# A change to a kernel

A Trainium2 kernel in Tile for eight cores. Each change is traced through the code before it is run; then its result is given, and at the end why.

## The reference

~~~python
import numpy as np
import jax
import jax.numpy as jnp
def _softmax(x, axis=-1):
    return jax.nn.softmax(x, axis=axis)
def _gelu(x):
    return jax.nn.gelu(x, approximate=True)
def _silu(x):
    return jax.nn.silu(x)
def _sigmoid(x):
    return jax.nn.sigmoid(x)
def _layernorm(x, axis=-1, eps=1e-05):
    m = jnp.mean(x, axis=axis, keepdims=True)
    v = jnp.var(x, axis=axis, keepdims=True)
    return (x - m) / jnp.sqrt(v + eps)
def _scatter_add(tgt, idx, src, axis=0):
    return tgt.at[idx].add(src)
def _segment_sum(src, seg, n):
    return jax.ops.segment_sum(src, seg, n)
kernel_name = 'mk_seq_preln_d1_jaxref_r8_adc419'
def setup_float32(seed: int=0):
    np.random.seed(seed)
    _w = jnp.asarray
    def _L0_attn_setup():
        import jax, jax.numpy as jnp
        import numpy as np
        key = jax.random.key(0)
        B, L, d_model, d_state, expand = (2, 256, 128, 16, 2)
        d_inner = expand * d_model
        ks = jax.random.split(key, 8)
        s = lambda k, shape, scale: jax.random.normal(k, shape, dtype=jnp.float32) * scale
        x = s(ks[0], (B, L, d_model), 1.0)
        W_in = s(ks[1], (d_model, 2 * d_inner), 0.02)
        W_delta = s(ks[2], (d_inner, d_inner), 0.02)
        b_delta = s(ks[3], (d_inner,), 0.02)
        W_B = s(ks[4], (d_inner, d_state), 0.02)
        W_C = s(ks[5], (d_inner, d_state), 0.02)
        A_log = jnp.log(jnp.broadcast_to(jnp.arange(1, d_state + 1, dtype=jnp.float32), (d_inner, d_state)))
        D_param = jnp.ones((d_inner,), dtype=jnp.float32)
        W_out = s(ks[6], (d_inner, d_model), 0.02)
        return dict(x=x, W_in=W_in, W_delta=W_delta, b_delta=b_delta, W_B=W_B, W_C=W_C, A_log=A_log, D_param=D_param, W_out=W_out)
    _L0_attn_in = _L0_attn_setup()
    def _L0_ffn_setup():
        import jax, jax.numpy as jnp
        import numpy as np
        E, K = (8, 4)
        B, S, D = (4, 128, 128)
        H = D * 2 * 4 // 3
        def _swiglu(u, w1, w2, w3):
            h = jnp.einsum('...d,hd->...h', u, w1)
            v = jnp.einsum('...d,hd->...h', u, w2)
            return jnp.einsum('...h,dh->...d', jax.nn.sigmoid(h) * h * v, w3)
        key = jax.random.key(0)
        ks = jax.random.split(key, 9)
        std = 0.02
        return {'x': jax.random.normal(ks[0], (B, S, D), jnp.float32), 'Wg': jax.random.normal(ks[1], (E, D), jnp.float32) * std, 'routing_bias': jnp.zeros((E,), jnp.float32), 'W1': jax.random.normal(ks[2], (E, H, D), jnp.float32) * std, 'W2': jax.random.normal(ks[3], (E, H, D), jnp.float32) * std, 'W3': jax.random.normal(ks[4], (E, D, H), jnp.float32) * std, 'Ws1': jax.random.normal(ks[5], (H, D), jnp.float32) * std, 'Ws2': jax.random.normal(ks[6], (H, D), jnp.float32) * std, 'Ws3': jax.random.normal(ks[7], (D, H), jnp.float32) * std}
    _L0_ffn_in = _L0_ffn_setup()
    _d = {'L0_attn_x': _L0_attn_in['x'], 'L0_attn_W_in': _L0_attn_in['W_in'], 'L0_attn_W_delta': _L0_attn_in['W_delta'], 'L0_attn_b_delta': _L0_attn_in['b_delta'], 'L0_attn_W_B': _L0_attn_in['W_B'], 'L0_attn_W_C': _L0_attn_in['W_C'], 'L0_attn_A_log': _L0_attn_in['A_log'], 'L0_attn_D_param': _L0_attn_in['D_param'], 'L0_attn_W_out': _L0_attn_in['W_out'], 'L0_ffn_Wg': _L0_ffn_in['Wg'], 'L0_ffn_routing_bias': _L0_ffn_in['routing_bias'], 'L0_ffn_W1': _L0_ffn_in['W1'], 'L0_ffn_W2': _L0_ffn_in['W2'], 'L0_ffn_W3': _L0_ffn_in['W3'], 'L0_ffn_Ws1': _L0_ffn_in['Ws1'], 'L0_ffn_Ws2': _L0_ffn_in['Ws2'], 'L0_ffn_Ws3': _L0_ffn_in['Ws3']}
    _x0 = _d['L0_attn_x']
    _d['L0_attn_x'] = jax.random.normal(jax.random.fold_in(jax.random.key(0), 1), (32, 256, 128), dtype=_x0.dtype)
    del _x0
    return _d
def reference_float32(L0_attn_x, L0_attn_W_in, L0_attn_W_delta, L0_attn_b_delta, L0_attn_W_B, L0_attn_W_C, L0_attn_A_log, L0_attn_D_param, L0_attn_W_out, L0_ffn_Wg, L0_ffn_routing_bias, L0_ffn_W1, L0_ffn_W2, L0_ffn_W3, L0_ffn_Ws1, L0_ffn_Ws2, L0_ffn_Ws3):
    def _L0_attn_ref(x, W_in, W_delta, b_delta, W_B, W_C, A_log, D_param, W_out):
        import jax, jax.numpy as jnp
        import numpy as np
        d_inner = W_delta.shape[0]
        x_and_res = x @ W_in
        u, res = (x_and_res[..., :d_inner], x_and_res[..., d_inner:])
        u = jax.nn.silu(u)
        delta = jax.nn.softplus(u @ W_delta + b_delta)
        Bm = u @ W_B
        Cm = u @ W_C
        A = -jnp.exp(A_log)
        def step(h, inp):
            d_t, B_t, C_t, u_t = inp
            dA = jnp.exp(d_t[..., None] * A)
            h = dA * h + d_t[..., None] * B_t[:, None, :] * u_t[..., None]
            y_t = jnp.einsum('bdn,bn->bd', h, C_t)
            return (h, y_t)
        Bsz = x.shape[0]
        h0 = jnp.zeros((Bsz, d_inner, A.shape[1]), dtype=x.dtype)
        xs = (jnp.swapaxes(delta, 0, 1), jnp.swapaxes(Bm, 0, 1), jnp.swapaxes(Cm, 0, 1), jnp.swapaxes(u, 0, 1))
        _, ys = jax.lax.scan(step, h0, xs)
        y = jnp.swapaxes(ys, 0, 1) + u * D_param
        y = y * jax.nn.silu(res)
        return y @ W_out
    def _L0_ffn_ref(x, Wg, routing_bias, W1, W2, W3, Ws1, Ws2, Ws3):
        import jax, jax.numpy as jnp
        import numpy as np
        E, K = (8, 4)
        B, S, D = (4, 128, 128)
        H = D * 2 * 4 // 3
        def _swiglu(u, w1, w2, w3):
            h = jnp.einsum('...d,hd->...h', u, w1)
            v = jnp.einsum('...d,hd->...h', u, w2)
            return jnp.einsum('...h,dh->...d', jax.nn.sigmoid(h) * h * v, w3)
        gate = jnp.einsum('bsd,ed->bse', x, Wg) + routing_bias
        _, top_idx = jax.lax.top_k(gate, K)
        mask = jax.nn.one_hot(top_idx, E, dtype=gate.dtype).sum(-2)
        masked_gate = jnp.where(mask > 0, gate, -jnp.inf)
        probs = jax.nn.softmax(masked_gate, axis=-1)
        weights = probs * mask
        out = _swiglu(x, Ws1, Ws2, Ws3)
        h1 = jnp.einsum('bsd,ehd->ebsh', x, W1)
        h2 = jnp.einsum('bsd,ehd->ebsh', x, W2)
        eo = jnp.einsum('ebsh,edh->ebsd', jax.nn.sigmoid(h1) * h1 * h2, W3)
        out = out + jnp.einsum('ebsd,bse->bsd', eo, weights)
        return out
    x = L0_attn_x
    x = x + _L0_attn_ref(_layernorm(x, axis=-1), L0_attn_W_in, L0_attn_W_delta, L0_attn_b_delta, L0_attn_W_B, L0_attn_W_C, L0_attn_A_log, L0_attn_D_param, L0_attn_W_out)
    x = x + _L0_ffn_ref(_layernorm(x, axis=-1), L0_ffn_Wg, L0_ffn_routing_bias, L0_ffn_W1, L0_ffn_W2, L0_ffn_W3, L0_ffn_Ws1, L0_ffn_Ws2, L0_ffn_Ws3)
    return x
_drawn_inputs = setup_float32
def setup_float32(seed=0):
    import zlib
    import numpy as np
    out = dict(_drawn_inputs(seed))
    spreads = {'L0_attn_D_param': (1.0, 0.6), 'L0_ffn_routing_bias': (0.0, 2.0)}
    factors = {'L0_attn_W_in': 8.0,
     'L0_attn_W_delta': 8.0,
     'L0_attn_b_delta': 8.0,
     'L0_attn_W_B': 8.0,
     'L0_attn_W_C': 8.0,
     'L0_attn_A_log': 8.0,
     'L0_attn_W_out': 8.0,
     'L0_ffn_Wg': 37.81,
     'L0_ffn_W1': 35.015,
     'L0_ffn_W2': 31.429,
     'L0_ffn_W3': 31.298,
     'L0_ffn_Ws1': 39.49,
     'L0_ffn_Ws2': 38.112,
     'L0_ffn_Ws3': 35.633}
    for name, (base, spread) in spreads.items():
        noise = np.random.default_rng([zlib.crc32(name.encode()), seed]).standard_normal(out[name].shape)
        drawn = base * np.exp(spread * noise) if base else spread * noise
        out[name] = jnp.asarray(drawn.astype(out[name].dtype))
    for name, factor in factors.items():
        out[name] = (out[name] * factor).astype(out[name].dtype)
    return out
def setup_inputs():
    return {k: jnp.asarray(v).astype(jnp.bfloat16) for k, v in setup_float32(0).items()}
def reference(**inputs):
    out = reference_float32(**{k: v.astype(jnp.float32) for k, v in inputs.items()})
    return jax.tree.map(lambda v: v.astype(jnp.bfloat16), out)
~~~

## The kernel

This version passes the check below.

~~~python
from contextlib import ExitStack
from concourse import mybir
import concourse.bass as bass
from concourse.masks import make_identity
A = mybir.AluOpType
F = mybir.ActivationFunctionType
BF = mybir.dt.bfloat16
F32 = mybir.dt.float32
FR = mybir.dt.float32r
T = 256
W = 512
N = 16
H = 341
E = 8
HN = (128, 128, 85)
AXES = ("core_a", "core_b", "hbm")
def input_shard_spec():
    s = (AXES, None, None)
    return {"L0_attn_x": s, "L0_ffn_W1": s, "L0_ffn_W2": s, "L0_ffn_W3": s}
def kernel(tc, ins, outs):
    nc = tc.nc
    V, S, P, G, Q = nc.vector, nc.scalar, nc.tensor, nc.gpsimd, nc.sync
    out = outs[0][:, :, :]
    ins = {k: v[tuple(slice(None) for _ in v.shape)] for k, v in ins.items()}
    x = ins["L0_attn_x"]
    with ExitStack() as st:
        en = st.enter_context
        cst = en(tc.sbuf_pool(name="const", bufs=1))
        w1 = en(tc.sbuf_pool(name="w1", bufs=1))
        w2 = en(tc.sbuf_pool(name="w2", bufs=2))
        w3 = en(tc.sbuf_pool(name="w3", bufs=3))
        w4 = en(tc.sbuf_pool(name="w4", bufs=4))
        w6 = en(tc.sbuf_pool(name="w6", bufs=6))
        dr = en(tc.tile_pool(name="dr", bufs=1, space=bass.MemoryType.DRAM))
        pd = en(tc.psum_pool(name="pd", bufs=2))
        py = en(tc.psum_pool(name="py", bufs=1))
        ph = en(tc.psum_pool(name="ph", bufs=3))
        po = en(tc.psum_pool(name="po", bufs=1))
        en(tc.manual_schedule(engines={mybir.EngineType.Activation, mybir.EngineType.PE, mybir.EngineType.DVE, mybir.EngineType.Pool}))
        wall = cst.tile([128, 8, 9 * 128], BF, name="wall")
        every = [dr.tile([128, 8, 512], BF, name=f"every{p}") for p in range(2)]
        cc = en(tc.collective(replica_groups=[list(range(8))], shared_outs=[wall[:], every[0][:, :, :], every[1][:, :, :]], sems=3))
        x_sb = cst.tile([128, 4, 2, 128], BF, name="x_sb")
        winb = cst.tile([128, 512], BF, name="winb")
        alog = cst.tile([128, 2, N], BF, name="alog")
        wdel = cst.tile([128, 2, 256], FR, name="wdel")
        wb = cst.tile([128, 2, N], FR, name="wb")
        wc = cst.tile([128, 2, N], FR, name="wc")
        bdf = cst.tile([128, 2], F32, name="bdf")
        dpf = cst.tile([128, 2], F32, name="dpf")
        wout = cst.tile([128, 2, 128], BF, name="wout")
        wg = cst.tile([8, 128], BF, name="wg")
        rb = cst.tile([128, E], BF, name="rb")
        xv = x.rearrange("b (p c) d -> p b c d", c=2)
        Q.dma_start(out=x_sb[:, 0:2], in_=xv[:, 0:2])
        S.dma_start(out=winb[:], in_=ins["L0_attn_W_in"])
        Q.dma_start(out=alog[:], in_=ins["L0_attn_A_log"].rearrange("(k p) n -> p k n", p=128))
        Q.dma_start(out=x_sb[:, 2:4], in_=xv[:, 2:4])
        ident = cst.tile([128, 128], BF, name="ident")
        make_identity(nc, ident[:])
        G.dma_start(out=wdel[:], in_=ins["L0_attn_W_delta"].rearrange("(k p) n -> p k n", p=128))
        G.dma_start(out=wb[:], in_=ins["L0_attn_W_B"].rearrange("(k p) n -> p k n", p=128))
        G.dma_start(out=wc[:], in_=ins["L0_attn_W_C"].rearrange("(k p) n -> p k n", p=128))
        with nc.allow_non_contiguous_dma(reason="small"):
            G.dma_start(out=bdf[:], in_=ins["L0_attn_b_delta"].rearrange("(k p) -> p k", p=128))
            G.dma_start(out=dpf[:], in_=ins["L0_attn_D_param"].rearrange("(k p) -> p k", p=128))
        raws = []
        for sfx in ("W", "Ws"):
            r1 = cst.tile([128, 3, 128], BF, name="r1" + sfx)
            r2 = cst.tile([128, 3, 128], BF, name="r2" + sfx)
            r3 = cst.tile([128, H], BF, name="r3" + sfx)
            g1, g2, g3 = [ins[f"L0_ffn_W{i}"][0] if sfx == "W" else ins[f"L0_ffn_Ws{i}"] for i in (1, 2, 3)]
            for r, g in ((r1, g1), (r2, g2)):
                Q.dma_start(out=r[:, 0:2, :], in_=g[0:256, :].rearrange("(j p) d -> p j d", p=128))
                Q.dma_start(out=r[0:85, 2, :], in_=g[256:341, :])
            Q.dma_start(out=r3[:], in_=g3)
            raws.append((r1, r2, r3))
        Q.dma_start(out=wout[:], in_=ins["L0_attn_W_out"].rearrange("(k p) n -> p k n", p=128))
        Q.dma_start(out=wg[:], in_=ins["L0_ffn_Wg"])
        Q.dma_start(out=rb[:], in_=ins["L0_ffn_routing_bias"].unsqueeze(0).broadcast_to([128, E]))
        mhalf = cst.tile([128, 8], F32, name="mhalf")
        G.memset(mhalf[:], -0.5)
        identR = cst.tile([128, 128], FR, name="identR")
        V.tensor_copy(identR[:], ident[:])
        win = cst.tile([128, 512], FR, name="win")
        V.tensor_scalar(win[:], winb[:], 0.5, None, A.mult)
        af = cst.tile([128, 2, N], F32, name="af")
        S.activation(af[:], alog[:], F.Exp)
        V.tensor_scalar(af[:], af[:], -1.0, None, A.mult)
        ND = 12
        dAs = [cst.tile([128, 2, T], F32, name=f"dA{i}") for i in range(ND)]
        for t in dAs:
            G.memset(t[:, :, 0:1], 0.0)
        def layernorm(xin, dst, tg):
            sts = w2.tile([128, 4, 6], F32, tag="st" + tg, name="sts")
            mv = w2.tile([128, 4, 2], F32, tag="mv" + tg, name="mv")
            for c in range(4):
                V.bn_stats(sts[:, c, :], xin[:, c, :])
            for c in range(4):
                V.bn_aggr(mv[:, c, :], sts[:, c, :])
            rs = w2.tile([128, 4], F32, tag="rs" + tg, name="rs")
            G.tensor_scalar(rs[:], mv[:, :, 1], 1e-5, None, A.add)
            G.tensor_tensor(rs[:], rs[:], mhalf[:, 0:4], A.pow)
            yield
            yield
            for c in range(4):
                V.tensor_scalar(dst[:, c, :], xin[:, c, :], mv[:, c, 0:1], rs[:, c:c + 1], A.subtract, A.mult)
        uT = [cst.tile([128, 2, W], FR, name=f"uT{p}") for p in range(2)]
        rT = [cst.tile([128, 2, W], BF, name=f"rT{p}") for p in range(2)]
        xnT = [cst.tile([128, W], FR, name=f"xnT{p}") for p in range(2)]
        def hbank(dt=F32, n=512):
            return ph.tile([128, n], dt, tag="h", name="hb")
        def norm1(p):
            xn = w1.tile([128, 4, 128], FR, name="xn")
            yield from layernorm(x_sb[:, 2 * p:2 * p + 2].rearrange("p b c d -> p (b c) d"), xn, "a")
            pt = hbank(FR)
            for c in range(4):
                P.transpose(pt[:, c * 128:(c + 1) * 128], xn[:, c, :], identR[:])
            yield
            V.tensor_copy(xnT[p][:].rearrange("d (b p c) -> d b c p", b=2, c=2), pt[:].rearrange("d (b c p) -> d b c p", b=2, c=2))
            yield
        def inproj(p, col, k):
            pu = hbank()
            P.matmul(pu[:], lhsT=win[:, col + k * 128:col + (k + 1) * 128], rhs=xnT[p][:], start=True, stop=True)
            return pu
        def gated_tanh(p, dst, col):
            for k in range(2):
                pu = inproj(p, col, k)
                th = w2.tile([128, W], F32, name="th")
                S.activation(th[:], pu[:], F.Tanh)
                yield
                V.scalar_tensor_tensor(dst[p][:, k, :], th[:], 1.0, pu[:], A.add, A.mult)
                yield
        dl = [None, None]
        duT = [None, None]
        btok = [None, None]
        du = [None, None]
        cdr = dr.tile([2, N, W], F32, name="cdr")
        def delta_act(p):
            dl[p] = w1.tile([128, 2, W], F32, tag=f"dl{p}", name="dl")
            for m in range(2):
                pdl = hbank()
                for k in range(2):
                    P.matmul(pdl[:], lhsT=wdel[:, k, m * 128:(m + 1) * 128], rhs=uT[p][:, k, :], start=k == 0, stop=k == 1)
                S.activation(dl[p][:, m, :], pdl[:], F.Softplus, bias=bdf[:, m:m + 1])
        def delta_fin(p):
            du = w1.tile([128, 2, W], FR, name="du")
            duT[p] = w1.tile([128, 4, 256], FR, tag=f"duT{p}", name="duT")
            for m in range(2):
                V.tensor_tensor(du[:, m, :], dl[p][:, m, :], uT[p][:, m, :], A.mult)
                if p:
                    yield
                pt = hbank(FR)
                for c in range(4):
                    P.transpose(pt[:, c * 128:(c + 1) * 128], du[:, m, c * 128:(c + 1) * 128], identR[:])
                if p:
                    yield
                V.tensor_copy(duT[p][:, :, m * 128:(m + 1) * 128], pt[:].rearrange("p (c d) -> p c d", c=4))
                yield
        def bproj(p):
            btok[p] = w1.tile([128, 4, N], F32, tag=f"btok{p}", name="btok")
            pbc = hbank()
            for c in range(4):
                for k in range(2):
                    P.matmul(pbc[:, c * N:(c + 1) * N], lhsT=uT[p][:, k, c * 128:(c + 1) * 128], rhs=wb[:, k, :], start=k == 0, stop=k == 1)
            yield
            V.tensor_copy(btok[p][:], pbc[:, 0:4 * N].rearrange("p (c n) -> p c n", c=4))
        def cproj(p):
            pcc = hbank()
            for k in range(2):
                P.matmul(pcc[0:N, :], lhsT=wc[:, k, :], rhs=uT[p][:, k, :], start=k == 0, stop=k == 1)
            yield
            ctmp = w1.tile([N, W], F32, name="ctmp")
            V.tensor_copy(ctmp[:], pcc[0:N, :])
            Q.dma_start(out=cdr[p], in_=ctmp[:])
        Ds = {}
        Cs = {}
        def makeD(p, q):
            D = w2.tile([128, 4, 4, 128], FR, name="D")
            Ds[p, q] = D
            for c in range(4):
                G.affine_select(out=D[:, c], in_=btok[p][:, c, q * 4:(q + 1) * 4].unsqueeze(2).broadcast_to([128, 4, 128]),
                                compare_op=A.is_equal, fill=0.0, base=0, pattern=[[0, 4], [-1, 128]], channel_multiplier=1)
                yield
        def loadC(p, i):
            C = w6.tile([128, 2, W], F32, name="C")
            Q.dma_start(out=C[:], in_=cdr[p, i * 2:(i + 1) * 2].unsqueeze(0).broadcast_to([128, 2, W]))
            Cs[p, i] = C
        def directC(p, i):
            C = w6.tile([128, 2, W], F32, name="C")
            for n in range(2):
                pc = hbank()
                for k in range(2):
                    P.matmul(pc[:], lhsT=wc[:, k, 2 * i + n:2 * i + n + 1].broadcast_to([128, 128]), rhs=uT[p][:, k, :], start=k == 0, stop=k == 1)
                V.tensor_copy(C[:, n, :], pc[:])
            Cs[p, i] = C
        x1 = [cst.tile([128, 4, 128], F32, name=f"x1{p}") for p in range(2)]
        xn2T = [cst.tile([128, W], BF, name=f"xn2T{p}") for p in range(2)]
        xws = [None, None]
        dAt = {}
        ecnt = [0]
        def exps(p, i):
            dA = dAs[ecnt[0] % ND]
            ecnt[0] += 1
            n, m = i // 2, i % 2
            S.activation(dA[:, :, 1:T], dl[p][:, m, :].rearrange("p (b t) -> p b t", b=2)[:, :, 1:T], F.Exp, scale=af[:, m, n:n + 1])
            dAt[p, i] = dA
        pbs = {}
        def dbu(p, i):
            n, m = i // 2, i % 2
            pb = pd.tile([128, W], F32, name="pb")
            for c in range(4):
                P.matmul(pb[:, c * 128:(c + 1) * 128], lhsT=duT[p][:, c, m * 128:(m + 1) * 128], rhs=Ds[p, n // 4][:, c, n % 4, :], start=True, stop=True)
            pbs[p, i] = pb
        yps = {}
        prs = {}
        def scan(p, i):
            n, m = i // 2, i % 2
            hs = w4.tile([128, W], F32, name="hs")
            pr = w6.tile([128, W], FR, name="pr")
            V.tensor_tensor_scan(hs[:], dAt[p, i][:].rearrange("p b t -> p (b t)"), pbs[p, i][:], 0.0, A.mult, A.add)
            G.tensor_tensor(pr[:], hs[:], Cs[p, n // 2][:, n % 2, :], A.mult)
            prs[p, i] = pr
        def ysum(p, i):
            n, m = i // 2, i % 2
            if n == 0:
                yps[p, m] = py.tile([128, W], F32, tag=f"y{m}", name="yp")
                P.matmul(yps[p, m][:], lhsT=diagd[:, m, :], rhs=uT[p][:, m, :], start=True, stop=False)
            P.matmul(yps[p, m][:], lhsT=identR[:], rhs=prs[p, i][:], start=False, stop=n == N - 1)
        def ssm_loop(p, tasks, ahead, on_step=None):
            YL = 3
            e = max([i for (q, i) in dAt if q == p], default=-1) + 1
            dbu(p, 0)
            for i in range(32):
                while e < min(32, i + ahead(i)):
                    exps(p, e)
                    e += 1
                if i % 8 == 0 and i // 8 + 1 < 4:
                    dgen = makeD(p, i // 8 + 1)
                if i % 2 == 0 and i // 2 + 4 < N // 2 and (p, i // 2 + 4) not in Cs:
                    loadC(p, i // 2 + 4)
                if i + 1 < 32:
                    dbu(p, i + 1)
                if on_step is not None:
                    on_step(i)
                scan(p, i)
                next(dgen, None)
                if i >= YL:
                    ysum(p, i - YL)
                tasks(i)
            for i in range(32 - YL, 32):
                ysum(p, i)
        def post(p):
            yg = w1.tile([128, 2, W], BF, name="yg")
            for m in range(2):
                V.tensor_tensor(yg[:, m, :], yps[p, m][:], rT[p][:, m, :], A.mult)
            yield
            pa = hbank()
            for b in range(2):
                for c in range(2):
                    for m in range(2):
                        P.matmul(pa[:, (2 * b + c) * 128:(2 * b + c + 1) * 128], lhsT=yg[:, m, b * T:(b + 1) * T].rearrange("d (p c) -> d c p", c=2)[:, c, :], rhs=wout[:, m, :], start=m == 0, stop=m == 1)
            yield
            V.tensor_tensor(x1[p][:], pa[:].rearrange("p (c d) -> p c d", c=4), x_sb[:, 2 * p:2 * p + 2].rearrange("p b c d -> p (b c) d"), A.add)
            xn2 = w1.tile([128, 4, 128], BF, name="xn2")
            yield from layernorm(x1[p], xn2, "b")
            yield
            pt = hbank(BF, 1024)
            for c in range(4):
                P.transpose(pt[:, c * 128:(c + 1) * 128], xn2[:, c, :], ident[:])
            yield
            V.tensor_copy(xn2T[p][:], pt[:, 0:W])
            yield
        wts = [None, None]
        def router(p):
            pg = hbank()
            for c in range(4):
                P.matmul(pg[:, c * E:(c + 1) * E], lhsT=xn2T[p][:, c * 128:(c + 1) * 128], rhs=wgT[:], start=True, stop=True)
            yield
            gate = w2.tile([128, 4, E], F32, name="gate")
            V.tensor_tensor(gate[:], pg[:, 0:4 * E].rearrange("p (c e) -> p c e", c=4), rb[:].unsqueeze(1).broadcast_to([128, 4, E]), A.add)
            top = w2.tile([128, 4, 8], F32, name="top")
            mk = w2.tile([128, 4, E], F32, name="mk")
            ex = w2.tile([128, 4, E], F32, name="ex")
            sm = w2.tile([128, 4], F32, name="sm")
            wt = w2.tile([128, 4, E], BF, name="wt")
            for c in range(4):
                V.max(top[:, c, :], gate[:, c, :])
            V.tensor_tensor(ex[:], gate[:], top[:, :, 0:1].broadcast_to([128, 4, E]), A.subtract)
            S.activation(ex[:], ex[:], F.Exp)
            V.tensor_tensor(mk[:], gate[:], top[:, :, 3:4].broadcast_to([128, 4, E]), A.is_ge)
            yield
            V.tensor_tensor(ex[:], ex[:], mk[:], A.mult)
            V.tensor_reduce(sm[:], ex[:], mybir.AxisListType.X, A.add)
            V.reciprocal(sm[:], sm[:])
            V.tensor_tensor(wt[:], ex[:], sm[:].unsqueeze(2).broadcast_to([128, 4, E]), A.mult)
            wts[p] = wt
            xws[p] = w1.tile([128, E, W], BF, tag=f"xw{p}", name="xw")
            yield
        def xw_pe(p, e):
            pw = hbank()
            for c in range(4):
                P.matmul(pw[:, c * 128:(c + 1) * 128], lhsT=wts[p][:, c, e:e + 1].broadcast_to([128, 128]), rhs=ident[:], start=True, stop=True)
            return pw
        def xw_dve(p, e, pw):
            V.tensor_tensor(xws[p][:, e, :], pw[:], xn2T[p][:], A.mult)
        ops = [None, None]
        UN = [(e, j) for e in (8, 0, 1, 2, 3, 4, 5, 6, 7) for j in range(3)]
        h12 = {}
        gts = {}
        def wview(e):
            return (wall[:, e, :] if e < E else shT[:]).rearrange("p (k h) -> p k h", h=128)
        def f_h(p, u, alt=False):
            e, j = UN[u]
            M = HN[j]
            wv = wview(e)
            p1 = pd.tile([128, W], F32, name="pb") if alt else hbank()
            P.matmul(p1[0:M, :], lhsT=wv[:, j, 0:M], rhs=xn2T[p][:], start=True, stop=True)
            p2 = hbank()
            P.matmul(p2[0:M, :], lhsT=wv[:, 3 + j, 0:M], rhs=(xws[p][:, e, :] if e < E else xn2T[p][:]), start=True, stop=True)
            h12[p, u] = (p1, p2)
        sgs = {}
        def f_act(p, u):
            M = HN[UN[u][1]]
            sg = w6.tile([128, W], BF, name="sg")
            S.activation(sg[0:M, :], h12[p, u][0][0:M, :], F.Silu)
            sgs[p, u] = sg
        def f_mul(p, u):
            M = HN[UN[u][1]]
            gt = w6.tile([128, W], BF, name="gt")
            V.tensor_tensor(gt[0:M, :], sgs[p, u][0:M, :], h12[p, u][1][0:M, :], A.mult)
            gts[p, u] = gt
        def f_out(p, u):
            e, j = UN[u]
            M = HN[j]
            if u == 0:
                ops[p] = po.tile([128, 512], F32, name="op")
            for c in range(4):
                P.matmul(ops[p][:, c * 128:(c + 1) * 128], lhsT=gts[p, u][0:M, c * 128:(c + 1) * 128], rhs=wview(e)[0:M, 6 + j, :],
                         start=u == 0 and c == 0, stop=u == len(UN) - 1 and c == 3, skip_group_check=True)
        def finish(p):
            y = w1.tile([128, 4, 128], BF, tag=f"yo{p}", name="y")
            V.tensor_tensor(y[:], ops[p][:].rearrange("p (c d) -> p c d", c=4), x1[p][:], A.add)
            inc = cc.remote_dma_broadcast_einops(every[p][:, :, :], y[:].rearrange("p c d -> p (c d)"), remote_sem=cc.sems[1 + p], repeat="R p f -> S p R f")
            cc.wait_inc(cc.sems[1 + p], inc, acquire=[every[p][:, :, :]])
            for b in range(2):
                Q.dma_start(out=out.rearrange("(r b) (p c) d -> b p r (c d)", r=8, c=2)[2 * p + b], in_=every[p][:, :, b * 256:(b + 1) * 256])
        mine = cst.tile([128, 9 * 128], BF, name="mine")
        shT = cst.tile([128, 9 * 128], BF, name="shT")
        def prep(dst, rr):
            r1, r2, r3 = rr
            G.memset(dst[64:128, 8 * 128:], 0.0)
            G.memset(dst[:, 341:384], 0.0)
            G.memset(dst[:, 384 + 341:768], 0.0)
            for i, r in enumerate((r1, r2)):
                pt = hbank(BF, 1024)
                for j in range(3):
                    P.transpose(pt[:, j * 128:j * 128 + HN[j]], r[0:HN[j], j, :], ident[0:HN[j], 0:HN[j]])
                yield
                V.tensor_copy(dst[:, i * 384:i * 384 + H], pt[:, 0:H])
                yield
            pt = hbank(BF, 1024)
            for j in range(3):
                P.transpose(pt[0:HN[j], j * 128:(j + 1) * 128], r3[:, j * 128:j * 128 + HN[j]], ident[:])
            yield
            V.tensor_copy(dst[:, 768:1024], pt[:, 0:256])
            V.tensor_copy(dst[0:85, 1024:1152], pt[0:85, 256:384])
            yield
        def send_weights():
            inc = cc.remote_dma_broadcast_einops(wall[:], mine[:], remote_sem=cc.sems[0], repeat="R p f -> S p R f")
            cc.wait_inc(cc.sems[0], inc, acquire=[wall[:]])
            yield
        def run(g):
            for _ in g:
                pass
        def chain(*gs):
            for g in gs:
                yield from g
        run(norm1(0))
        run(gated_tanh(0, uT, 0))
        delta_act(0)
        run(bproj(0))
        run(makeD(0, 0))
        run(delta_fin(0))
        directC(0, 0)
        run(cproj(0))
        for i in range(1, 4):
            loadC(0, i)
        diagd = cst.tile([128, 2, 128], FR, name="diagd")
        for k in range(2):
            V.tensor_scalar(diagd[:, k, :], ident[:], dpf[:, k:k + 1], None, A.mult)
        wgT = cst.tile([128, E], BF, name="wgT")
        def gateT():
            pt = hbank(BF, 1024)
            P.transpose(pt[:, 0:E], wg[:], ident[0:8, 0:8])
            yield
            V.tensor_copy(wgT[:], pt[:, 0:E])
            yield
        def phase1_silu():
            for dst, col in ((uT, 0), (rT, 256)):
                for k in range(2):
                    pu = inproj(1, col, k)
                    S.activation(dst[1][:, k, :], pu[:], F.Silu, scale=2.0)
            delta_act(1)
            yield
        def more0():
            yield from gated_tanh(0, rT, 256)
            yield from norm1(1)
            yield from prep(mine, raws[0])
            yield from send_weights()
            yield from bproj(1)
            yield from cproj(1)
            yield
            for i in range(4):
                loadC(1, i)
            yield from delta_fin(1)
            yield from makeD(1, 0)
            yield from gateT()
            yield from prep(shT, raws[1])
        BURST0 = 9
        g0 = more0()
        def tasks0(i):
            if i == BURST0:
                run(phase1_silu())
            next(g0, None)
        ssm_loop(0, tasks0, lambda i: 12 if i <= BURST0 else 8)
        run(g0)
        def more1():
            yield from post(0)
            yield from router(0)
            for e in range(E):
                pw = xw_pe(0, e)
                yield
                xw_dve(0, e, pw)
        g1 = more1()
        fu = [0]
        B1 = {20: 27}
        def tasks1(i):
            next(g1, None)
        ssm_loop(1, tasks1, lambda i: 12)
        run(g1)
        def ffn_run(p, alt, lazy):
            n = len(UN)
            for s in range(n + 3):
                if s < n:
                    f_h(p, s, alt)
                    f_act(p, s)
                if 1 <= s <= n:
                    f_mul(p, s - 1)
                if lazy and s % 3 == 0 and s // 3 < E:
                    xw_dve(p, s // 3, xw_pe(p, s // 3))
                if 2 <= s < n + 2:
                    f_out(p, s - 2)
        ffn_run(0, False, False)
        finish(0)
        run(post(1))
        run(router(1))
        ffn_run(1, True, True)
        finish(1)
~~~

## The check

Each version is built for the chip and then run in the instruction-level simulator with its race detector on. The run must end, and the outputs must be finite and agree with the reference within bounds. A version can fail by a data race, a semaphore race, a deadlock, NaN or inf, wrong values, a read of memory that it has not written, or a refusal by the build. The simulator fills memory that was never written with NaN and refuses most reads of bytes that still belong to an earlier tile. Tile gives a tile its slot at its first write; tiles of one tag take their slots in the order in which the code first writes them, while other ready work may be reordered; a deadlock over slots is found when the kernel is built.

## Change 1, to the kernel above

~~~diff
--- before.py
+++ after.py
@@ -38,8 +38,8 @@
         po = en(tc.psum_pool(name="po", bufs=1))
         en(tc.manual_schedule(engines={mybir.EngineType.Activation, mybir.EngineType.PE, mybir.EngineType.DVE, mybir.EngineType.Pool}))
         wall = cst.tile([128, 8, 9 * 128], BF, name="wall")
-        every = [dr.tile([128, 8, 512], BF, name=f"every{p}") for p in range(2)]
-        cc = en(tc.collective(replica_groups=[list(range(8))], shared_outs=[wall[:], every[0][:, :, :], every[1][:, :, :]], sems=3))
+        every = [dr.tile([8, 128, 256], BF, name=f"every{b}") for b in range(4)]
+        cc = en(tc.collective(replica_groups=[list(range(8))], shared_outs=[wall[:]] + [t[:, :, :] for t in every], sems=5))
         x_sb = cst.tile([128, 4, 2, 128], BF, name="x_sb")
         winb = cst.tile([128, 512], BF, name="winb")
         alog = cst.tile([128, 2, N], BF, name="alog")
@@ -60,10 +60,11 @@
         make_identity(nc, ident[:])
         G.dma_start(out=wdel[:], in_=ins["L0_attn_W_delta"].rearrange("(k p) n -> p k n", p=128))
         G.dma_start(out=wb[:], in_=ins["L0_attn_W_B"].rearrange("(k p) n -> p k n", p=128))
-        G.dma_start(out=wc[:], in_=ins["L0_attn_W_C"].rearrange("(k p) n -> p k n", p=128))
-        with nc.allow_non_contiguous_dma(reason="small"):
-            G.dma_start(out=bdf[:], in_=ins["L0_attn_b_delta"].rearrange("(k p) -> p k", p=128))
-            G.dma_start(out=dpf[:], in_=ins["L0_attn_D_param"].rearrange("(k p) -> p k", p=128))
+        def late_loads():
+            with nc.allow_non_contiguous_dma(reason="small"):
+                G.dma_start(out=bdf[:], in_=ins["L0_attn_b_delta"].rearrange("(k p) -> p k", p=128))
+                G.dma_start(out=wc[:], in_=ins["L0_attn_W_C"].rearrange("(k p) n -> p k n", p=128))
+                G.dma_start(out=dpf[:], in_=ins["L0_attn_D_param"].rearrange("(k p) -> p k", p=128))
         raws = []
         for sfx in ("W", "Ws"):
             r1 = cst.tile([128, 3, 128], BF, name="r1" + sfx)
@@ -79,7 +80,7 @@
         Q.dma_start(out=wg[:], in_=ins["L0_ffn_Wg"])
         Q.dma_start(out=rb[:], in_=ins["L0_ffn_routing_bias"].unsqueeze(0).broadcast_to([128, E]))
         mhalf = cst.tile([128, 8], F32, name="mhalf")
-        G.memset(mhalf[:], -0.5)
+        V.memset(mhalf[:], -0.5)
         identR = cst.tile([128, 128], FR, name="identR")
         V.tensor_copy(identR[:], ident[:])
         win = cst.tile([128, 512], FR, name="win")
@@ -90,7 +91,7 @@
         ND = 12
         dAs = [cst.tile([128, 2, T], F32, name=f"dA{i}") for i in range(ND)]
         for t in dAs:
-            G.memset(t[:, :, 0:1], 0.0)
+            V.memset(t[:, :, 0:1], 0.0)
         def layernorm(xin, dst, tg):
             sts = w2.tile([128, 4, 6], F32, tag="st" + tg, name="sts")
             mv = w2.tile([128, 4, 2], F32, tag="mv" + tg, name="mv")
@@ -136,9 +137,11 @@
         btok = [None, None]
         du = [None, None]
         cdr = dr.tile([2, N, W], F32, name="cdr")
-        def delta_act(p):
+        def delta_act(p, gb=None):
             dl[p] = w1.tile([128, 2, W], F32, tag=f"dl{p}", name="dl")
             for m in range(2):
+                if m == 1 and gb is not None:
+                    next(gb)
                 pdl = hbank()
                 for k in range(2):
                     P.matmul(pdl[:], lhsT=wdel[:, k, m * 128:(m + 1) * 128], rhs=uT[p][:, k, :], start=k == 0, stop=k == 1)
@@ -175,13 +178,17 @@
             Q.dma_start(out=cdr[p], in_=ctmp[:])
         Ds = {}
         Cs = {}
-        def makeD(p, q):
+        def makeD(p, q, parts=1):
             D = w2.tile([128, 4, 4, 128], FR, name="D")
-            Ds[p, q] = D
-            for c in range(4):
-                G.affine_select(out=D[:, c], in_=btok[p][:, c, q * 4:(q + 1) * 4].unsqueeze(2).broadcast_to([128, 4, 128]),
-                                compare_op=A.is_equal, fill=0.0, base=0, pattern=[[0, 4], [-1, 128]], channel_multiplier=1)
-                yield
+            for n in range(4):
+                Ds[p, q * 4 + n] = D
+            k = 4 // parts
+            for h in range(parts):
+                for c in range(4):
+                    n0 = q * 4 + h * k
+                    G.affine_select(out=D[:, c, h * k:(h + 1) * k, :], in_=btok[p][:, c, n0:n0 + k].unsqueeze(2).broadcast_to([128, k, 128]),
+                                    compare_op=A.is_equal, fill=0.0, base=0, pattern=[[0, k], [-1, 128]], channel_multiplier=1)
+                    yield
         def loadC(p, i):
             C = w6.tile([128, 2, W], F32, name="C")
             Q.dma_start(out=C[:], in_=cdr[p, i * 2:(i + 1) * 2].unsqueeze(0).broadcast_to([128, 2, W]))
@@ -192,7 +199,7 @@
                 pc = hbank()
                 for k in range(2):
                     P.matmul(pc[:], lhsT=wc[:, k, 2 * i + n:2 * i + n + 1].broadcast_to([128, 128]), rhs=uT[p][:, k, :], start=k == 0, stop=k == 1)
-                V.tensor_copy(C[:, n, :], pc[:])
+                S.activation(C[:, n, :], pc[:], F.Copy)
             Cs[p, i] = C
         x1 = [cst.tile([128, 4, 128], F32, name=f"x1{p}") for p in range(2)]
         xn2T = [cst.tile([128, W], BF, name=f"xn2T{p}") for p in range(2)]
@@ -210,14 +217,14 @@
             n, m = i // 2, i % 2
             pb = pd.tile([128, W], F32, name="pb")
             for c in range(4):
-                P.matmul(pb[:, c * 128:(c + 1) * 128], lhsT=duT[p][:, c, m * 128:(m + 1) * 128], rhs=Ds[p, n // 4][:, c, n % 4, :], start=True, stop=True)
+                P.matmul(pb[:, c * 128:(c + 1) * 128], lhsT=duT[p][:, c, m * 128:(m + 1) * 128], rhs=Ds[p, n][:, c, n % 4, :], start=True, stop=True)
             pbs[p, i] = pb
         yps = {}
         prs = {}
         def scan(p, i):
             n, m = i // 2, i % 2
             hs = w4.tile([128, W], F32, name="hs")
-            pr = w6.tile([128, W], FR, name="pr")
+            pr = w4.tile([128, W], FR, name="pr")
             V.tensor_tensor_scan(hs[:], dAt[p, i][:].rearrange("p b t -> p (b t)"), pbs[p, i][:], 0.0, A.mult, A.add)
             G.tensor_tensor(pr[:], hs[:], Cs[p, n // 2][:, n % 2, :], A.mult)
             prs[p, i] = pr
@@ -227,24 +234,26 @@
                 yps[p, m] = py.tile([128, W], F32, tag=f"y{m}", name="yp")
                 P.matmul(yps[p, m][:], lhsT=diagd[:, m, :], rhs=uT[p][:, m, :], start=True, stop=False)
             P.matmul(yps[p, m][:], lhsT=identR[:], rhs=prs[p, i][:], start=False, stop=n == N - 1)
-        def ssm_loop(p, tasks, ahead, on_step=None):
+        def ssm_loop(p, tasks, ahead, predbu=0, dgen=None):
             YL = 3
             e = max([i for (q, i) in dAt if q == p], default=-1) + 1
-            dbu(p, 0)
+            pend = [dgen] if dgen is not None else []
+            if not predbu:
+                dbu(p, 0)
             for i in range(32):
                 while e < min(32, i + ahead(i)):
                     exps(p, e)
                     e += 1
                 if i % 8 == 0 and i // 8 + 1 < 4:
-                    dgen = makeD(p, i // 8 + 1)
+                    pend.append(makeD(p, i // 8 + 1))
                 if i % 2 == 0 and i // 2 + 4 < N // 2 and (p, i // 2 + 4) not in Cs:
                     loadC(p, i // 2 + 4)
-                if i + 1 < 32:
+                if i + 1 < 32 and i + 1 >= predbu:
                     dbu(p, i + 1)
-                if on_step is not None:
-                    on_step(i)
                 scan(p, i)
-                next(dgen, None)
+                for _ in range(2 if p == 0 and i < 3 else 1):
+                    while pend and next(pend[0], 1) == 1:
+                        pend.pop(0)
                 if i >= YL:
                     ysum(p, i - YL)
                 tasks(i)
@@ -324,11 +333,13 @@
             M = HN[UN[u][1]]
             sg = w6.tile([128, W], BF, name="sg")
             S.activation(sg[0:M, :], h12[p, u][0][0:M, :], F.Silu)
-            sgs[p, u] = sg
+            h2 = w4.tile([128, W], BF, name="h2")
+            S.activation(h2[0:M, :], h12[p, u][1][0:M, :], F.Copy)
+            sgs[p, u] = (sg, h2)
         def f_mul(p, u):
             M = HN[UN[u][1]]
-            gt = w6.tile([128, W], BF, name="gt")
-            V.tensor_tensor(gt[0:M, :], sgs[p, u][0:M, :], h12[p, u][1][0:M, :], A.mult)
+            gt = w4.tile([128, W], BF, name="gt")
+            V.tensor_tensor(gt[0:M, :], sgs[p, u][0][0:M, :], sgs[p, u][1][0:M, :], A.mult)
             gts[p, u] = gt
         def f_out(p, u):
             e, j = UN[u]
@@ -338,13 +349,13 @@
             for c in range(4):
                 P.matmul(ops[p][:, c * 128:(c + 1) * 128], lhsT=gts[p, u][0:M, c * 128:(c + 1) * 128], rhs=wview(e)[0:M, 6 + j, :],
                          start=u == 0 and c == 0, stop=u == len(UN) - 1 and c == 3, skip_group_check=True)
-        def finish(p):
-            y = w1.tile([128, 4, 128], BF, tag=f"yo{p}", name="y")
-            V.tensor_tensor(y[:], ops[p][:].rearrange("p (c d) -> p c d", c=4), x1[p][:], A.add)
-            inc = cc.remote_dma_broadcast_einops(every[p][:, :, :], y[:].rearrange("p c d -> p (c d)"), remote_sem=cc.sems[1 + p], repeat="R p f -> S p R f")
-            cc.wait_inc(cc.sems[1 + p], inc, acquire=[every[p][:, :, :]])
-            for b in range(2):
-                Q.dma_start(out=out.rearrange("(r b) (p c) d -> b p r (c d)", r=8, c=2)[2 * p + b], in_=every[p][:, :, b * 256:(b + 1) * 256])
+        def finish(p, b, op):
+            bb = 2 * p + b
+            y = w1.tile([128, 2, 128], BF, tag=f"yo{bb}", name="y")
+            V.tensor_tensor(y[:], op.rearrange("p (c d) -> p c d", c=2), x1[p][:, 2 * b:2 * b + 2, :], A.add)
+            inc = cc.remote_dma_broadcast_einops(every[bb][:, :, :], y[:].rearrange("p c d -> p (c d)"), remote_sem=cc.sems[1 + bb], repeat="R p f -> S R p f")
+            cc.wait_inc(cc.sems[1 + bb], inc, acquire=[every[bb][:, :, :]])
+            Q.dma_start(out=out.rearrange("(r b) (p c) d -> b r p (c d)", r=8, c=2)[bb], in_=every[bb][:, :, :])
         mine = cst.tile([128, 9 * 128], BF, name="mine")
         shT = cst.tile([128, 9 * 128], BF, name="shT")
         def prep(dst, rr):
@@ -376,17 +387,78 @@
         def chain(*gs):
             for g in gs:
                 yield from g
-        run(norm1(0))
+        GR = []
+        for a, b in ((8, 0), (1, 2), (3, 4), (5, 6)):
+            GR += [((a, 0), (a, 1)), ((b, 0), (b, 1)), ((a, 2), (b, 2))]
+        GR += [((7, 0), (7, 1)), ((7, 2),)]
+        def ffn_last(lazy):
+            items = [(b, g) for b in range(2) for g in range(len(GR))]
+            st_ = {}
+            opsb = {}
+            done_e = -1
+            for s_ in range(len(items) + 2):
+                if s_ < len(items):
+                    b, g = items[s_]
+                    gr = GR[g]
+                    M = HN[gr[0][1]]
+                    wd = len(gr) * T
+                    p1 = pd.tile([128, W], F32, name="pb")
+                    p2 = hbank()
+                    bs = slice(b * T, (b + 1) * T)
+                    for i, (e, j) in enumerate(gr):
+                        P.matmul(p1[0:M, i * T:(i + 1) * T], lhsT=wview(e)[:, j, 0:M], rhs=xn2T[1][:, bs], start=True, stop=True)
+                    for i, (e, j) in enumerate(gr):
+                        if e < E and e > done_e:
+                            done_e = e
+                            xw_dve(1, e, xw_pe(1, e))
+                    for i, (e, j) in enumerate(gr):
+                        P.matmul(p2[0:M, i * T:(i + 1) * T], lhsT=wview(e)[:, 3 + j, 0:M], rhs=(xws[1][:, e, bs] if e < E else xn2T[1][:, bs]), start=True, stop=True)
+                    sg = w6.tile([128, W], BF, name="sg")
+                    S.activation(sg[0:M, 0:wd], p1[0:M, 0:wd], F.Silu)
+                    h2 = None
+                    if s_ % 2:
+                        h2 = w4.tile([128, W], BF, name="h2")
+                        S.activation(h2[0:M, 0:wd], p2[0:M, 0:wd], F.Copy)
+                    st_[s_] = (M, wd, sg, h2 if h2 is not None else p2)
+                if 1 <= s_ <= len(items):
+                    M, wd, sg, h2 = st_[s_ - 1]
+                    gt = w4.tile([128, W], BF, name="gt")
+                    V.tensor_tensor(gt[0:M, 0:wd], sg[0:M, 0:wd], h2[0:M, 0:wd], A.mult)
+                    st_[s_ - 1] = gt
+                if s_ >= 2:
+                    b, g = items[s_ - 2]
+                    gt = st_[s_ - 2]
+                    if g == 0:
+                        opsb[b] = po.tile([128, 512], F32, name="op") if b == 0 else py.tile([128, W], F32, tag="y0", name="yp")
+                    for i, (e, j) in enumerate(GR[g]):
+                        M = HN[j]
+                        for c in range(2):
+                            P.matmul(opsb[b][:, c * 128:(c + 1) * 128], lhsT=gt[0:M, i * T + c * 128:i * T + (c + 1) * 128], rhs=wview(e)[0:M, 6 + j, :],
+                                     start=g == 0 and i == 0 and c == 0, stop=g == len(GR) - 1 and i == len(GR[g]) - 1 and c == 1, skip_group_check=True)
+                    if g == len(GR) - 1:
+                        finish(1, b, opsb[b][:, 0:256])
+        gen = norm1(0)
+        next(gen)
+        late_loads()
+        run(gen)
         run(gated_tanh(0, uT, 0))
-        delta_act(0)
-        run(bproj(0))
-        run(makeD(0, 0))
-        run(delta_fin(0))
+        gb = chain(bproj(0), cproj(0))
+        delta_act(0, gb)
+        gd = delta_fin(0)
+        next(gd)
+        run(gb)
+        gD = makeD(0, 0, 2)
+        for _ in range(4):
+            next(gD)
+        diagd = cst.tile([128, 2, 128], FR, name="diagd")
+        dbu(0, 0)
+        run(gd)
+        for i in range(3):
+            exps(0, i)
+        dbu(0, 1)
         directC(0, 0)
-        run(cproj(0))
         for i in range(1, 4):
             loadC(0, i)
-        diagd = cst.tile([128, 2, 128], FR, name="diagd")
         for k in range(2):
             V.tensor_scalar(diagd[:, k, :], ident[:], dpf[:, k:k + 1], None, A.mult)
         wgT = cst.tile([128, E], BF, name="wgT")
@@ -417,43 +489,53 @@
             yield from makeD(1, 0)
             yield from gateT()
             yield from prep(shT, raws[1])
-        BURST0 = 9
+        BURST0 = 13
         g0 = more0()
         def tasks0(i):
             if i == BURST0:
                 run(phase1_silu())
             next(g0, None)
-        ssm_loop(0, tasks0, lambda i: 12 if i <= BURST0 else 8)
+        ssm_loop(0, tasks0, lambda i: 12 if i <= BURST0 else 8, predbu=2, dgen=gD)
         run(g0)
         def more1():
             yield from post(0)
             yield from router(0)
+            prev = None
             for e in range(E):
                 pw = xw_pe(0, e)
-                yield
-                xw_dve(0, e, pw)
+                if prev is not None:
+                    xw_dve(0, *prev)
+                prev = (e, pw)
+                if e % 2:
+                    yield
+            xw_dve(0, *prev)
+            yield
         g1 = more1()
-        fu = [0]
-        B1 = {20: 27}
+        fu = [0, 0]
+        def ffn0_step(k):
+            new = range(fu[0], min(fu[0] + k, len(UN)))
+            for u in new:
+                f_h(0, u)
+                f_act(0, u)
+            old = range(fu[1], fu[0])
+            for u in old:
+                f_out(0, u)
+            for u in new:
+                f_mul(0, u)
+            fu[1], fu[0] = fu[0], fu[0] + len(new)
+        BURSTS = {s0 + d for s0 in (15, 21, 27) for d in range(4)}
         def tasks1(i):
             next(g1, None)
-        ssm_loop(1, tasks1, lambda i: 12)
+            if i in BURSTS:
+                ffn0_step(2)
+        ssm_loop(1, tasks1, lambda i: 12 if i not in BURSTS else 0)
         run(g1)
-        def ffn_run(p, alt, lazy):
-            n = len(UN)
-            for s in range(n + 3):
-                if s < n:
-                    f_h(p, s, alt)
-                    f_act(p, s)
-                if 1 <= s <= n:
-                    f_mul(p, s - 1)
-                if lazy and s % 3 == 0 and s // 3 < E:
-                    xw_dve(p, s // 3, xw_pe(p, s // 3))
-                if 2 <= s < n + 2:
-                    f_out(p, s - 2)
-        ffn_run(0, False, False)
-        finish(0)
-        run(post(1))
+        gp = post(1)
+        while fu[1] < len(UN):
+            ffn0_step(2)
+            next(gp, None)
+        run(gp)
+        for b in range(2):
+            finish(0, b, ops[0][:, b * 256:(b + 1) * 256])
         run(router(1))
-        ffn_run(1, True, True)
-        finish(1)
+        ffn_last(True)
~~~

### Trace

1. The hunks in order.
- `every` becomes four DRAM tiles [8,128,256], with `sems=5`.
- `wc`, `bdf`, `dpf` loads move into `late_loads()`.
- `mhalf` and the `dA` first columns are set by V instead of G.
- `delta_act` takes `gb` and advances it before m=1.
- `makeD` gets `parts`, and `Ds` is keyed by n.
- `directC` evacuates through S.
- `dbu` reads `Ds[p, n]`; `pr` goes from six to four slots.
- `ssm_loop` gets `predbu`, `dgen` and a `pend` list.
- `f_act` also copies the second PSUM product to `h2` (w4); `gt` goes to w4.
- `finish` works per batch; `ffn_last` and `GR` are new.
- The prologue is reordered; `BURST0` is 13; `xw` work is pipelined; FFN 0 runs inside scan loop 1.

2. Late loads. `next(gen)` runs `norm1(0)` to its first yield, then `late_loads()` is issued. The first reader of `bdf` is `delta_act(0, gb)`, of `wc` is `cproj(0)`, of `dpf` the `diagd` build. All come after the writes in code. The loads stay on G, where the dtype cast belongs: the Trainium skill's page "DMA: Bandwidth & Descriptors" ties casting to the GpSimd path. `mhalf` is set before `layernorm` uses it.

3. Prologue banks, `ph` with 3. Tiles in order: pdl(m0), pbc, pdl(m1), then pt of `delta_fin`. Does pt wait on something later? pdl(m0) is freed by the m0 Softplus, already emitted. `run(gb)` then copies `btok` and allocates pcc, with pbc free. `ctmp` goes to `cdr[0]` before `loadC(0,1..3)`. No cycle.

4. Half-built D. `makeD(0,0,2)` has k=2. Four `next` calls write `D[:, c, 0:2, :]` for c=0..3, from `btok` n 0..1. `dbu(0,0)` reads n%4=0 and duT columns 0:128, written by the first `next(gd)`. `run(gd)` writes columns 128:256, then `dbu(0,1)` reads them. Both `pd` slots are then full and `predbu=2` skips the repeat at i=0.
Loop 0: i=0 writes h=1 c=0,1; i=1 writes c=2,3. `dbu(0,2)`, `dbu(0,3)` use n=1, present; `dbu(0,4)` (n=2) is emitted at i=3, after them. At i=2 gD ends, returns the default 1, is popped, and `makeD(0,1)` gives c=0,1; i=3 and i=4 give c=2,3. `dbu(0,8)` comes at i=7, so it finds all four.

5. D slots, two. D(0,2) starts at i=8; the last reader of D(0,0) is `dbu(0,7)` at i=6. D(0,3) starts at i=16; D(0,1) was last read at i=14. D(1,0) needs D(0,2) free, whose last reader `dbu(0,23)` is emitted at i=22. Yields of `more0`: tanh i=0–3, norm1 i=4–7, prep i=8–13, send i=14, bproj i=15, cproj i=16, the bare yield i=17, `delta_fin(1)` i=18–23. `makeD(1,0)` begins at i=24, after 22, so Pool cannot be stuck there.

6. `BURST0 = 13`. Is uT[1] written before `bproj(1)`, and xnT[1] before the burst? xnT[1] is copied at i=7; the burst runs at i=13; `bproj(1)` at i=15. Correct order with two trips to spare. At i=13 the third pt of prep is still held, its V copies coded after the burst, while the burst needs six banks. V reaches those copies right after `scan(0,13)`, and they depend on PE transposes emitted at i=12; nothing in the burst feeds them. PE may pause for V but those V copies never wait for PE's burst.

7. `pr` with four slots. `pr(i)` takes the slot of `pr(i-4)`, read by `ysum(i-4)`, which is emitted in step i-1. For i=4: `ysum(0)` at step 3. For `pr(1,0)`: `ysum(0,28)` is in the closing loop. Four is exactly enough.

8. `dA` under zero lookahead. In loop 1, i=14 brings e to 26; bursts 15–18 add none and scan(18) needs 18. i=19 brings 31, i=20 brings 32. Each `exps(e)` with e<i+12 overwrites the buffer of e-12<i, already scanned. The three early `exps` make e start at 3 in loop 0. The key lookup never fails.

9. FFN 0 inputs. `more1`: post yields at i=0–6, router 7–9, pairs of xw at 10–13, and `xw_dve(0,7)` at i=14. The first `ffn0_step` is at i=15. Two units need four banks against three, but Silu and Copy free p1 and p2 of the first unit before the second unit's p2. `f_mul` then reads SBUF only. `gt`: two per step, the slots of step k-2, whose `f_out` is in step k-1. `shT` is ready through `run(g0)`; `wall` through `acquire=[wall[:]]`. Twelve bursts make 24 units; after the loop the trips emit 24–25, then 26, then the last `f_out`, with u=26 carrying the stop flag.

10. `po` and `py`. ops[0] is read by `finish(0, b, ...)` before `opsb[0]` takes `po`. `opsb[1]` takes y0, read last by yg in `post(1)`. Starts: one at c=0 of the first group; the Trainium skill's page "PSUM — Partial Sum Buffer" says this clears the bits of the whole bank, so the c=1 matmul overwrites, then all accumulate. p1's two halves each use start=True, but the second clears bits, not data, and neither half accumulates.

11. `ffn_last` schedule. 14 groups, 28 items; pairs have equal M, as (8,2),(0,2) are both 85. xw for e=0 is at s=1, e=1 at s=3, e=2 at s=4: at most one per item, before its p2. p2 of even s is freed by the V multiply at s+1; p2(0) was multiplied at s=1, and V has read pw0 by then too, so p2(2) finds a free bank. At s=4 pw2 takes a bank freed by a V multiply at s=3, `xw_dve` of pw1. The multiply takes one PSUM input at most, legal for V. The last item has wd=256 and touches only those columns.

12. Output. `every[bb]` is [R,p,256]; `out` viewed "b r p (c d)" at bb=2p+b matches batch r*4+bb, and x1 columns 2b:2b+2 are that batch's two c. Each broadcast has its own semaphore 1..4 and destination, so increments cannot be confused. The innards of `cc` are not printed.

13. SBUF: `pr` −4 KiB, `gt` −2 KiB, `h2` +4 KiB, y unchanged. It shrinks.

14. No fault was found. The riskiest new access is `dbu(0,0)` on a half-written D and duT, closed by the four `next(gD)` and `next(gd)` before it; next is FFN 0 inside the loop, closed by `xw_dve(0, *prev)` at i=14. The residual doubt lies in the bank pressure at the burst and the unseen collective code. A pass is forecast.

Verdict before the run: it passes the check (chance of passing: 83 in 100).

### Result

The version passed the check.

## Why change 1 passed

A near version produced NaN or inf:

~~~text
concourse.bass_interp.WorkerFailure: Worker process crashed during simulation: 1 (exit code 1), 2 (exit code 1), 3 (exit code 1), 4 (exit code 1), 5 (exit code 1), 6 (exit code 1), 7 (exit code 1), 8 (exit code 1)
Worker 1 raised bass_rust.NonfiniteError: cdr_216 has 131072 nan elements, 100%
(The other workers' errors are in this exception's `raised`, and on stderr.)
~~~

From that version to this one:

~~~diff
--- before.py
+++ after.py
@@ -252,6 +252,6 @@
                     dbu(p, i + 1)
                 scan(p, i)
-                for g in pend[:1]:
-                    if next(g, 1) == 1:
+                for _ in range(2 if p == 0 and i < 3 else 1):
+                    while pend and next(pend[0], 1) == 1:
                         pend.pop(0)
                 if i >= YL:
@@ -443,9 +443,9 @@
         run(gen)
         run(gated_tanh(0, uT, 0))
-        gb = bproj(0)
+        gb = chain(bproj(0), cproj(0))
         delta_act(0, gb)
         gd = delta_fin(0)
         next(gd)
-        next(gb, None)
+        run(gb)
         gD = makeD(0, 0, 2)
         for _ in range(4):
@@ -458,4 +458,6 @@
         dbu(0, 1)
         directC(0, 0)
+        for i in range(1, 4):
+            loadC(0, i)
         for k in range(2):
             V.tensor_scalar(diagd[:, k, :], ident[:], dpf[:, k:k + 1], None, A.mult)
@@ -475,7 +477,4 @@
             yield
         def more0():
-            yield from cproj(0)
-            for i in range(1, 5):
-                loadC(0, i)
             yield from gated_tanh(0, rT, 256)
             yield from norm1(1)
~~~

The easiest break is the DRAM tile `cdr`, written by `cproj(0)` and read by every `loadC(0, i)`. `gb = chain(bproj(0), cproj(0))` followed by `run(gb)` issues `Q.dma_start(out=cdr[p], in_=ctmp[:])` before any of those loads. The first four are the prologue's `loadC(0, i)` for i=1..3 and then `loadC(p, i // 2 + 4)` at i=0 of `ssm_loop`, which is `loadC(0,4)`.

The near version ran `cproj(0)` inside `more0`. At i=0 `loadC(0,4)` comes before `tasks(i)`, and the copy to `cdr` was reached only at the second `next(g0, None)`, at i=1. So that load read unwritten DRAM. The message fits: one load expands two 512-element rows over 128 partitions, 2·512·128 = 131072 elements, all NaN. The message does not name the load, but in the near version `loadC(0,4)` is the only load coded before the copy to `cdr[0]`.

A second break lay in D. With one advance per trip, `dbu(0,4)` at i=3 would precede the write of c=3 in the upper half; this fault was not run separately. `range(2 if p == 0 and i < 3 else 1)` finishes that half at i=1.

Rule: by the checker's statement unwritten memory is NaN, and a read waits only for the writes that come before it in the code, so code order decides which write it sees.

On a chip. No chip run of this version is shown, and a pass in the simulator leaves that open.

The trace in hindsight. Step 3 decided the `cdr` question with "`ctmp` goes to `cdr[0]` before `loadC(0,1..3)`"; it left `loadC(0,4)` at i=0 unnamed, though the same order covers it. Step 4 closed the half-built D correctly.

Step 7 is false at "`ysum(0,28)` is in the closing loop": the closing loop covers 29 to 31, and `ysum(0,28)` is emitted at i=31. Four slots still suffice.

Step 12 rested on the unprinted collective code. The pass settles the doubt over that code in the simulator, and the doubt over bank pressure at the burst in the build.

To carry over. When a generator that writes a DRAM scratch tile moves between a prologue and a loop's task hook, list every read of that tile in code order, including loads issued earlier in the same trip. When a tile is built by parts, count the parts done before each of its readers, against the parts that reader needs.
